# A change to a kernel

A Trainium2 kernel in Tile for eight cores. Each change is traced through the code before it is run; then its result is given, and at the end why.

## The inputs

From the reference program:

~~~python
kernel_name = 'mk_seq_preln_d1_jaxref_r8_f909ba'
_drawn_inputs = setup_float32
def setup_float32(seed: int=0):
    np.random.seed(seed)
    _w = jnp.asarray
    def _L0_attn_setup():
        import jax, jax.numpy as jnp
        import numpy as np
        D_MODEL = 128
        N_HEADS = 16
        D_K = D_MODEL // N_HEADS
        B, S = (4, 256)
        key = jax.random.key(0)
        ks = jax.random.split(key, 9)
        sc = 1.0 / np.sqrt(D_MODEL)
        return {'x': jax.random.normal(ks[0], (B, S, D_MODEL), dtype=jnp.float32), 'Wq': jax.random.normal(ks[1], (D_MODEL, D_MODEL), dtype=jnp.float32) * sc, 'bq': jax.random.normal(ks[2], (D_MODEL,), dtype=jnp.float32) * 0.02, 'Wk': jax.random.normal(ks[3], (D_MODEL, D_MODEL), dtype=jnp.float32) * sc, 'bk': jax.random.normal(ks[4], (D_MODEL,), dtype=jnp.float32) * 0.02, 'Wv': jax.random.normal(ks[5], (D_MODEL, D_MODEL), dtype=jnp.float32) * sc, 'bv': jax.random.normal(ks[6], (D_MODEL,), dtype=jnp.float32) * 0.02, 'Wo': jax.random.normal(ks[7], (D_MODEL, D_MODEL), dtype=jnp.float32) * sc, 'bo': jax.random.normal(ks[8], (D_MODEL,), dtype=jnp.float32) * 0.02}
    _L0_attn_in = _L0_attn_setup()
    def _L0_ffn_setup():
        import jax, jax.numpy as jnp
        import numpy as np
        B, S, D, F, E = (8, 128, 128, 512, 8)
        EPS = 1e-05
        key = jax.random.key(0)
        ks = jax.random.split(key, 4)
        s = 0.02
        return {'input_features': jax.random.normal(ks[0], (B, S, D), jnp.float32), 'centroids': jax.random.normal(ks[1], (E, D), jnp.float32) * 0.1, 'ln_g': jnp.ones((E, D), jnp.float32), 'ln_b': jnp.zeros((E, D), jnp.float32), 'w1': jax.random.normal(ks[2], (E, D, F), jnp.float32) * s, 'b1': jnp.zeros((E, F), jnp.float32), 'w2': jax.random.normal(ks[3], (E, F, D), jnp.float32) * s, 'b2': jnp.zeros((E, D), jnp.float32)}
    _L0_ffn_in = _L0_ffn_setup()
    _d = {'L0_attn_x': _L0_attn_in['x'], 'L0_attn_Wq': _L0_attn_in['Wq'], 'L0_attn_bq': _L0_attn_in['bq'], 'L0_attn_Wk': _L0_attn_in['Wk'], 'L0_attn_bk': _L0_attn_in['bk'], 'L0_attn_Wv': _L0_attn_in['Wv'], 'L0_attn_bv': _L0_attn_in['bv'], 'L0_attn_Wo': _L0_attn_in['Wo'], 'L0_attn_bo': _L0_attn_in['bo'], 'L0_ffn_centroids': _L0_ffn_in['centroids'], 'L0_ffn_ln_g': _L0_ffn_in['ln_g'], 'L0_ffn_ln_b': _L0_ffn_in['ln_b'], 'L0_ffn_w1': _L0_ffn_in['w1'], 'L0_ffn_b1': _L0_ffn_in['b1'], 'L0_ffn_w2': _L0_ffn_in['w2'], 'L0_ffn_b2': _L0_ffn_in['b2']}
    _x0 = _d['L0_attn_x']
    _d['L0_attn_x'] = jax.random.normal(jax.random.fold_in(jax.random.key(0), 1), (4, 1024, 128), dtype=_x0.dtype)
    del _x0
    return _d
def setup_float32(seed=0):
    import zlib
    import numpy as np
    out = dict(_drawn_inputs(seed))
    spreads = {'L0_ffn_ln_g': (1.0, 0.6),
     'L0_ffn_ln_b': (0.0, 2.0),
     'L0_ffn_b1': (0.0, 0.638),
     'L0_ffn_b2': (0.0, 0.1)}
    factors = {'L0_attn_bq': 21.886, 'L0_attn_bk': 64.0}
    for name, (base, spread) in spreads.items():
        noise = np.random.default_rng([zlib.crc32(name.encode()), seed]).standard_normal(out[name].shape)
        drawn = base * np.exp(spread * noise) if base else spread * noise
        out[name] = jnp.asarray(drawn.astype(out[name].dtype))
    for name, factor in factors.items():
        out[name] = (out[name] * factor).astype(out[name].dtype)
    return out
def setup_inputs():
    return {k: jnp.asarray(v).astype(jnp.bfloat16) for k, v in setup_float32(0).items()}
~~~

## The kernel

This version passes the check below.

~~~python
import math
from concourse import mybir
import concourse.bass as bass
from concourse.masks import make_identity
F32 = mybir.dt.float32
BF = mybir.dt.bfloat16
AF = mybir.ActivationFunctionType
OP = mybir.AluOpType
ET = mybir.EngineType
AX = mybir.AxisListType
EPS = 1e-5
NE = 8
BOUND = 64.0
AVG2 = 0.007826805114746094
ONES2 = 1.0019378662109375
def input_shard_spec():
    return {"L0_attn_x": (("core_a", "core_b"), None, None)}
def kernel(tc, ins, outs):
    nc = tc.nc
    out = outs[0]
    x_in = ins["L0_attn_x"]
    with (
        tc.sbuf_pool(name="cst", bufs=1) as cst,
        tc.sbuf_pool(name="pp", bufs=14) as pp,
        tc.sbuf_pool(name="wk", bufs=2) as wk,
        tc.psum_pool(name="ms", bufs=2) as msp,
    ):
        scm = tc.psum_pool(name="sc", bufs=3)
        scp = scm.__enter__()
        C = lambda shape, dt, name: cst.tile(shape, dt, name=name)
        xt = C([128, 2, 2, 2, 128], BF, "xt")
        xtf = xt[:].rearrange("p a h i d -> p (a h i) d")
        xq = C([128, 2, 2, 128], BF, "xq")
        wraw = {n: C([128, 128], BF, "raw" + n) for n in ("Wq", "Wk", "Wv")}
        brow = C([1, 2, 16, 32], BF, "brow")
        bvb = C([128, 16, 8], BF, "bvb")
        wqp = C([128, 16, 32], BF, "wqp")
        wkp = C([128, 16, 32], BF, "wkp")
        zz = C([128, 512], BF, "zz")
        epst = C([128, 1], F32, "epst")
        eps2 = C([128, 1], F32, "eps2")
        mhalf = C([128, 4], F32, "mhalf")
        one1 = C([1, 128], BF, "one1")
        ident = C([128, 128], BF, "ident")
        vaug = C([128, 8, 16, 32], BF, "vaug")
        wop = C([128, 4, 128], BF, "wop")
        gbc = C([128, 128], BF, "gbc")
        b1r = C([128, 512], BF, "b1r")
        avg = C([128, 128], BF, "avg")
        w1 = C([128, NE, 512], BF, "w1")
        w2 = C([128, 4, NE, 128], BF, "w2")
        b2bc = C([128, NE, 128], BF, "b2bc")
        iota8 = C([128, 8], F32, "iota8")
        identf = C([128, 128], F32, "identf")
        ident3 = C([128, 128], BF, "ident3")
        lastr = C([128, 1], F32, "lastr")
        selc = C([128, 8, 128], BF, "selc")
        mln = C([128, NE, 128], BF, "mln")
        w1p = C([128, NE, 512], BF, "w1p")
        gT = C([128, 72], F32, "gT")
        gTb = C([128, 8], BF, "gTb")
        xT = C([128, 1024], BF, "xT")
        QT = C([128, 4, 512], BF, "QT")
        KT = C([128, 4, 1024], BF, "KT")
        KTi = KT[:].rearrange("p g (a n) -> p (g a) n", a=2)
        QTi = QT[:].rearrange("p g (t n) -> p (g t) n", t=4)
        Pd = C([128, 4, 4, 512], BF, "Pd")
        bcol = C([128, 8], F32, "bcol")
        xnb = [C([128, 128], BF, f"xnb{i}") for i in range(2)]
        xbt = C([128, 128], BF, "xbt")
        sq = C([128, 4, 1536], BF, "sq")
        blk = C([128, 4], BF, "blk")
        nm2 = C([128, 2], BF, "nm2")
        flag = C([1, 1], mybir.dt.int32, "flag")
        st = C([128, 8, 6], F32, "st")
        mv = C([128, 8, 2], F32, "mv")
        rstd = C([128, 8], F32, "rstd")
        nmr = C([128, 8], F32, "nmr")
        xh = C([128, 8, 128], BF, "xh")
        with tc.manual_schedule():
            half_pe = nc.tensor.partition_id() % 2
            xv = x_in[0].rearrange("(h p a i) d -> a p h (i d)", h=2, a=2, i=2)
            for a in range(2):
                nc.sync.dma_start(out=xt[:, a].rearrange("p h i d -> p h (i d)"), in_=xv[a])
            for n in ("Wk", "Wq"):
                nc.scalar.dma_start(out=wraw[n][:], in_=ins["L0_attn_" + n][:, :])
            nc.scalar.preload_act_table_set("natural_log_exp_and_others")
            nc.vector.memset(zz[:].bitcast(F32), 0.0)
            nc.vector.memset(brow[:].bitcast(F32), 0.0)
            nc.vector.memset(brow[:, 1, :, 8:9], 1.0)
            nc.sync.dma_start(out=brow[:, 1, :, 0:8], in_=ins["L0_attn_bk"][:].rearrange("(o h d) -> o h d", o=1, d=8))
            nc.sync.dma_start(out=brow[:, 0, :, 0:8], in_=ins["L0_attn_bq"][:].rearrange("(o h d) -> o h d", o=1, d=8))
            nc.sync.dma_start(out=wraw["Wv"][:], in_=ins["L0_attn_Wv"][:, :])
            nc.sync.dma_start(out=bvb[:].rearrange("p h d -> p (h d)"), in_=ins["L0_attn_bv"][:].partition_broadcast(128))
            make_identity(nc, ident[:])
            nc.gpsimd.memset(one1[:], 1.0)
            nc.gpsimd.memset(gbc[:], 0.0)
            nc.gpsimd.memset(b1r[:].bitcast(F32), 0.0)
            nc.gpsimd.memset(avg[:].bitcast(F32), AVG2)
            nc.sync.dma_start(out=gbc[0:8, :], in_=ins["L0_ffn_ln_g"][:, :])
            nc.sync.dma_start(out=gbc[32:40, :], in_=ins["L0_ffn_ln_b"][:, :])
            nc.sync.dma_start(out=gbc[64:72, :], in_=ins["L0_ffn_centroids"][:, :])
            nc.sync.dma_start(out=b1r[0:8, :], in_=ins["L0_ffn_b1"][:, :])
            for e in range(0, NE, 2):
                nc.sync.dma_start(out=w1[:, e:e + 2, :], in_=ins["L0_ffn_w1"][e:e + 2, :, :].rearrange("e d f -> d e f"))
            nc.gpsimd.memset(wop[:], 0.0)
            for j in range(4):
                nc.sync.dma_start(
                    out=wop[32 * j:32 * j + 8, :, :],
                    in_=ins["L0_attn_Wo"][:, :].rearrange("(g j d) m -> j d g m", g=4, j=4)[j],
                )
            nc.sync.dma_start(out=wop[8:9, 0, :], in_=ins["L0_attn_bo"][:].rearrange("(o m) -> o m", o=1))
            nc.sync.dma_start(out=b2bc[:].rearrange("p e m -> p (e m)"), in_=ins["L0_ffn_b2"][:, :].rearrange("e m -> (e m)").partition_broadcast(128))
            for f in range(4):
                nc.sync.dma_start(out=w2[:, f], in_=ins["L0_ffn_w2"][:, f * 128:(f + 1) * 128, :].rearrange("e f m -> f e m"))
            nc.gpsimd.memset(vaug[:].bitcast(F32), ONES2)
            nc.gpsimd.memset(mhalf[:], -0.5)
            nc.gpsimd.tensor_copy(lastr[:], ident[:, 127:128])
            nc.gpsimd.tensor_scalar(ident3[:], ident[:], lastr[:], None, op0=OP.subtract)
            nc.gpsimd.memset(ident3[:, 127:128], 0.0)
            nc.gpsimd.memset(selc[:].bitcast(F32), 0.0)
            nc.gpsimd.tensor_copy(selc[:, :, 127:128].rearrange("k e o -> k (e o)"), ident[:, 0:8])
            nc.gpsimd.tensor_copy(identf[:], ident[:])
            nc.gpsimd.iota(iota8[:], pattern=[[1, 8]], base=0, channel_multiplier=0, allow_small_or_imprecise_dtypes=True)
            for i in range(2):
                nc.gpsimd.memset(xnb[i][:, 127:128], 1.0)
            nc.gpsimd.memset(blk[:], 0.0)
            for j in range(4):
                nc.gpsimd.memset(blk[32 * j:32 * j + 32, j:j + 1], 1.0)
            half_pool = nc.gpsimd.partition_id() % 2
            nc.gpsimd.tensor_copy(xq[:], xt[:, :, bass.ds(half_pool, 1), :, :].rearrange("p a h i d -> p a (h i) d"))
            nc.vector.memset(epst[:], EPS)
            nc.vector.memset(eps2[:], EPS * EPS)
            nc.vector.memset(wkp[:].bitcast(F32), 0.0)
            nc.vector.memset(wqp[:].bitcast(F32), 0.0)
            nc.vector.memset(xbt[:], 1.0)
            def prep_w(dst, n):
                nc.vector.tensor_copy(dst[:, :, 0:8], wraw[n][:].rearrange("p (h d) -> p h d", d=8))
            def stats(i):
                nc.vector.bn_stats(st[:, i, :], xtf[:, i, :])
            def aggr(i):
                nc.vector.bn_aggr(mv[:, i, :], st[:, i, :])
            def norm(i):
                nc.vector.tensor_scalar(xh[:, i, :], xtf[:, i, :], mv[:, i, 0:1], rstd[:, i:i + 1], op0=OP.subtract, op1=OP.mult)
            warm = msp.tile([128, 512], F32, tag="m", name="warm")
            def spin(n, w=512):
                for _ in range(n):
                    nc.tensor.matmul(warm[:, 0:w], zz[:, 0:128], zz[:, 0:w], start=True, stop=True, skip_group_check=True)
            bp = msp.tile([128, 8], F32, tag="m", name="bp")
            spin(10)
            prep_w(wkp, "Wk")
            stats(0)
            stats(1)
            aggr(0)
            stats(2)
            aggr(1)
            stats(3)
            aggr(2)
            aggr(3)
            nc.scalar.activation(rstd[:, 0:4], mv[:, 0:4, 1], AF.Ln, bias=epst[:])
            nc.scalar.activation(rstd[:, 0:4], rstd[:, 0:4], AF.Exp, scale=-0.5)
            prep_w(wqp, "Wq")
            stats(4)
            stats(5)
            nc.vector.scalar_tensor_tensor(nmr[:, 3:4], mv[:, 3:4, 0], -1.0, rstd[:, 3:4], op0=OP.mult, op1=OP.mult)
            for i in range(3):
                norm(i)
            nc.scalar.activation(xh[:, 3, :], xtf[:, 3, :], AF.Identity, scale=rstd[:, 3:4], bias=nmr[:, 3:4])
            tps = [scp.tile([128, 256], BF, tag="s", name="tp") for _ in range(2)]
            for i in range(4):
                nc.tensor.transpose(tps[i // 2][:, (i % 2) * 128:(i % 2 + 1) * 128], xh[:, i, :], ident[:])
            for i in range(8):
                nc.tensor.matmul(bp[:, i:i + 1], brow[:].rearrange("o a h d -> o (a h d)")[:, i * 128:(i + 1) * 128], one1[:, 0:1], start=(i == 0), stop=True, skip_group_check=True)
            spin(2)
            stats(6)
            nc.vector.tensor_copy(xT[:, 0:256], tps[0][:])
            nc.scalar.copy(xT[:, 256:512], tps[1][:])
            nc.vector.tensor_copy(bcol[:], bp[:])
            stats(7)
            for i in range(4, 8):
                aggr(i)
            nc.scalar.activation(rstd[:, 4:8], mv[:, 4:8, 1], AF.Ln, bias=epst[:])
            nc.scalar.activation(rstd[:, 4:8], rstd[:, 4:8], AF.Exp, scale=-0.5)
            wqf = wqp[:].rearrange("p h d -> p (h d)")
            wkf = wkp[:].rearrange("p h d -> p (h d)")
            xTv = xT[:].rearrange("p (a h n) -> p a h n", a=2, h=2)
            def bias_add(dst, src, b):
                nc.vector.tensor_scalar(dst, src, b, None, op0=OP.add)
            def mm_q(t):
                ps = msp.tile([128, 4, 128], F32, tag="m", name="qps")
                for g in range(4):
                    nc.tensor.matmul(ps[:, g, :], wqf[:, g * 128:(g + 1) * 128], xTv[:, t // 2, bass.ds(half_pe, 1), (t % 2) * 128:(t % 2 + 1) * 128], start=True, stop=True)
                return ps
            def add_q(ps, t, g0):
                nc.vector.tensor_tensor(QT[:, g0:4, t * 128:(t + 1) * 128], ps[:, g0:4, :], bcol[:, g0:4].unsqueeze(2).to_broadcast([128, 4 - g0, 128]), op=OP.add)
            qps = mm_q(0)
            kpp = []
            for i in range(2):
                kps = scp.tile([128, 256], F32, tag="s", name="kps")
                nc.tensor.matmul(kps[:], wkf[:, 0:128], xT[:, i * 256:(i + 1) * 256], start=True, stop=True)
                kpp.append(kps)
            bias_add(QT[:, 0, 0:128], qps[:, 0], bcol[:, 0:1])
            bias_add(KT[:, 0, 0:256], kpp[0][:], bcol[:, 4:5])
            nc.scalar.activation(KT[:, 0, 256:512], kpp[1][:], AF.Identity, bias=bcol[:, 4:5])
            kps1 = msp.tile([128, 512], F32, tag="m", name="kps1")
            nc.tensor.matmul(kps1[:], wkf[:, 128:256], xT[:, 0:512], start=True, stop=True)
            add_q(qps, 0, 1)
            bias_add(KT[:, 1, 0:512], kps1[:], bcol[:, 5:6])
        def proj_q(t):
            add_q(mm_q(t), t, 0)
        def proj_k(g, a):
            ps = msp.tile([128, 512], F32, tag="m", name="kps")
            nc.tensor.matmul(ps[:], wkf[:, g * 128:(g + 1) * 128], xT[:, a * 512:(a + 1) * 512], start=True, stop=True)
            bias_add(KT[:, g, a * 512:(a + 1) * 512], ps[:], bcol[:, 4 + g:5 + g])
        def ln_c():
            for i in range(4, 8):
                norm(i)
            tp = msp.tile([128, 512], BF, tag="m", name="tp")
            for i in range(4):
                nc.tensor.transpose(tp[:, i * 128:(i + 1) * 128], xh[:, 4 + i, :], ident[:])
            nc.vector.tensor_copy(xT[:, 512:1024], tp[:])
        def proj_v(a):
            ps = msp.tile([128, 4, 16, 8], F32, tag="m", name="vps")
            for i in range(4):
                nc.tensor.matmul(ps[:, i].rearrange("p h d -> p (h d)"), xT[:, (a * 4 + i) * 128:(a * 4 + i + 1) * 128], wraw["Wv"][:], start=True, stop=True)
            nc.vector.tensor_tensor(
                vaug[:, a * 4:a * 4 + 4, :, 0:8], ps[:],
                bvb[:].unsqueeze(1).to_broadcast([128, 4, 16, 8]), op=OP.add)
        sc_scale = 1.0 / math.sqrt(8.0)
        order = [(0, g, a) for a in range(2) for g in range(4)]
        order += [(t, g, a) for t in range(1, 4) for g in range(4) for a in range(2)]
        P = {}
        def at_g(ap, g):
            if isinstance(g, int):
                return ap[:, g]
            return ap[:, bass.ds(g, 1)].rearrange("p o n -> p (o n)")
        def score_mm(t, g, a, ss=None):
            if ss is None:
                ss = [scp.tile([128, 2, 512], F32, tag="s", name="s") for _ in range(2)]
            for u in range(4):
                for j in range(4):
                    kt = a * 4 + u
                    nc.tensor.matmul(
                        ss[j // 2][:, j % 2, u * 128:(u + 1) * 128],
                        KT[32 * j:32 * j + 32, g, kt * 128:(kt + 1) * 128],
                        QT[32 * j:32 * j + 32, g, t * 128:(t + 1) * 128],
                        start=True, stop=True,
                    )
            return ss
        def score_exp(ss, dst=None):
            if dst is None:
                dst = [pp.tile([128, 2, 512], BF, tag="p", name="p") for _ in range(2)]
            for s, p in zip(ss, dst):
                nc.scalar.activation(p[:], s[:], AF.Exp, scale=sc_scale)
            return dst
        obs = {}
        cur = {}
        def pv_half(t, g, a, ps=None, v=None):
            if a == 0:
                cur["o"] = msp.tile([128, 128], F32, tag="m", name="o")
            o = cur["o"]
            if ps is None:
                ps = P[(t, g, a)]
            for u in range(4):
                for j in range(4):
                    nc.tensor.matmul(
                        o[32 * j:32 * j + 32, :], vaug[:, a * 4 + u, 4 * g + j, :] if v is None else v[:, a * 4 + u, j, :],
                        ps[j // 2][:, j % 2, u * 128:(u + 1) * 128],
                        start=(a == 0 and u == 0), stop=(a == 1 and u == 3),
                    )
            if a == 1:
                attn_norm(t, g, o[:])
        def pv(t, g):
            pv_half(t, g, 0)
            pv_half(t, g, 1)
        def attn_norm(t, g, o):
            if t not in obs:
                obs[t] = wk.tile([128, 4, 128], BF, tag="ob", name="ob")
            ot = wk.tile([128, 4, 32], F32, tag="ot", name="ot")
            nc.vector.transpose(ot[:].rearrange("p a d -> p (a d)"), o)
            rc = wk.tile([128, 4], F32, tag="rc", name="rc")
            nc.vector.reciprocal(rc[:], ot[:, :, 8])
            on = wk.tile([128, 4, 32], BF, tag="on", name="on")
            nc.vector.tensor_tensor(on[:], ot[:], rc[:].unsqueeze(2).to_broadcast([128, 4, 32]), op=OP.mult)
            nc.vector.transpose(at_g(obs[t][:], g), on[:].rearrange("p a d -> p (a d)"))
        def sq_k(g, a):
            nc.gpsimd.tensor_tensor(sq[:, g, 512 + a * 512:1024 + a * 512], KT[:, g, a * 512:(a + 1) * 512], KT[:, g, a * 512:(a + 1) * 512], op=OP.mult)
        def sq_q(g):
            nc.gpsimd.tensor_tensor(sq[:, g, 0:512], QT[:, g, :], QT[:, g, :], op=OP.mult)
        def norms_mm():
            ps = msp.tile([128, 48, 4], F32, tag="m", name="nps")
            for i in range(12):
                for g in range(4):
                    nc.tensor.matmul(ps[:, 4 * i + g, :], sq[:, g, i * 128:(i + 1) * 128], blk[:], start=True, stop=True)
            nc.vector.reduce_max(nm2[:, 0:1], ps[:, 0:16, :], axis=AX.XY)
            nc.vector.reduce_max(nm2[:, 1:2], ps[:, 16:48, :], axis=AX.XY)
        def flag_mm():
            ps = msp.tile([1, 2, 128], F32, tag="m", name="fps")
            for i in range(2):
                nc.tensor.matmul(ps[:, i, :], nm2[:, i:i + 1], ident[:], start=True, stop=True)
            fm = wk.tile([1, 2], F32, tag="fm", name="fm")
            nc.vector.reduce_max(fm[:], ps[:], axis=AX.X)
            nc.vector.tensor_scalar(fm[:, 0:1], fm[:, 0:1], fm[:, 1:2], None, op0=OP.mult)
            nc.vector.tensor_scalar(flag[:], fm[:, 0:1], 8.0 * BOUND * BOUND, None, op0=OP.is_gt)
        def vaugi(i):
            return vaug[:, bass.ds((i % 2) * 4, 4), bass.ds((i // 2) * 4, 4), :]
        def stage(i, t, ng):
            q = wk.tile([128, 128], BF, tag="fq", name="fq")
            k = wk.tile([128, 512], BF, tag="fk", name="fk")
            nc.vector.tensor_copy(q[:], QT[:, bass.ds(i // 2, 1), t * 128:(t + 1) * 128].rearrange("p o n -> p (o n)"))
            nc.vector.tensor_copy(k[:], KTi[:, bass.ds(i, 1), :].rearrange("p o n -> p (o n)"))
            return q, k
        def redo(q, k, dst):
            for j in range(4):
                ps = msp.tile([128, 512], F32, tag="m", name="rs")
                for u in range(4):
                    nc.tensor.matmul(ps[:, u * 128:(u + 1) * 128], k[32 * j:32 * j + 32, u * 128:(u + 1) * 128], q[32 * j:32 * j + 32, :], start=True, stop=True)
                nc.scalar.activation(dst(j), ps[:], AF.Exp, scale=sc_scale)
        def guard(n, ahead):
            rv = nc.values_load(flag[0:1, 0:1], min_val=0, max_val=1)
            with tc.If(rv != 0, preferred_fallthrough_block=True):
                mx = wk.tile([128, 16, 4, 2], F32, tag="mx", name="mx")
                with tc.For_i(0, 16) as i:
                    q = wk.tile([128, 128], BF, tag="fq", name="fq")
                    k = wk.tile([128, 1024], BF, tag="fk2", name="fk2")
                    nc.vector.tensor_copy(q[:], QTi[:, bass.ds(i, 1), :].rearrange("p o n -> p (o n)"))
                    nc.vector.tensor_copy(k[:], KT[:, bass.ds(i // 4, 1), :].rearrange("p o n -> p (o n)"))
                    mi = wk.tile([128, 4, 2], F32, tag="mi", name="mi")
                    for j in range(4):
                        for a in range(2):
                            ps = msp.tile([128, 512], F32, tag="m", name="ms")
                            nc.tensor.matmul(ps[:], q[32 * j:32 * j + 32, :], k[32 * j:32 * j + 32, a * 512:(a + 1) * 512], start=True, stop=True)
                            nc.vector.reduce_max(mi[:, j, a:a + 1], ps[:], axis=AX.X)
                    nc.vector.tensor_copy(mx[:, bass.ds(i, 1), :, :].rearrange("p o j a -> p (o j) a"), mi[:])
                mxb = wk.tile([128, 4, 16], F32, tag="mxb", name="mxb")
                nc.vector.reduce_max(mxb[:], mx[:].rearrange("p i j a -> p j i a"), axis=AX.X)
                mxn = wk.tile([128, 64], BF, tag="mxn", name="mxn")
                nc.vector.tensor_scalar(mxn[:], mxb[:].rearrange("p j i -> p (j i)"), -1.0, None, op0=OP.mult)
                tps = msp.tile([64, 128], BF, tag="m", name="mtp")
                nc.tensor.transpose(tps[:], mxn[:], ident[:])
                mT = wk.tile([64, 128], BF, tag="mT", name="mT")
                nc.vector.tensor_copy(mT[:], tps[:])
                for j in range(4):
                    nc.sync.dma_start(out=QT[32 * j + 8:32 * j + 9, :, :].rearrange("o g (t n) -> o (g t) n", t=4), in_=mT[16 * j:16 * j + 16, :])
                osb = wk.tile([128, 4, 2, 128], F32, tag="osb", name="osb")
                osi = osb[:].rearrange("p g a n -> p (g a) n")
                with tc.For_i(0, 8) as i:
                    q, k = stage(i, 0, 8)
                    v = wk.tile([128, 4, 4, 32], BF, tag="fv", name="fv")
                    nc.vector.tensor_copy(v[:], vaugi(i))
                    fp = wk.tile([128, 4, 512], BF, tag="fp", name="fp")
                    redo(q, k, lambda j: fp[:, j, :])
                    o = msp.tile([128, 128], F32, tag="m", name="o")
                    for u in range(4):
                        for j in range(4):
                            nc.tensor.matmul(o[32 * j:32 * j + 32, :], v[:, u, j, :], fp[:, j, u * 128:(u + 1) * 128], start=(u == 0), stop=(u == 3))
                    nc.vector.tensor_copy(osi[:, bass.ds(i, 1), :].rearrange("p o n -> p (o n)"), o[:])
                for g in range(4):
                    nc.vector.tensor_tensor(osb[:, g, 0, :], osb[:, g, 0, :], osb[:, g, 1, :], op=OP.add)
                    attn_norm(0, g, osb[:, g, 0, :])
                with tc.For_i(0, n) as i:
                    q, k = stage(i, 1, n)
                    fp = wk.tile([128, 4, 512], BF, tag="fp", name="fp")
                    redo(q, k, lambda j: fp[:, j, :])
                    nc.vector.tensor_copy(Pd[:, bass.ds(i, 1), :, :].rearrange("p o j n -> p (o j) n"), fp[:])
                score_mm(*ahead[0], ahead[1])
        def setup_slices():
            def s_gbc():
                ps = msp.tile([128, 128], BF, tag="m", name="gps")
                nc.tensor.transpose(ps[:], gbc[:], ident[:])
                nc.vector.tensor_copy(gT[:], ps[:, 0:72])
                nc.vector.tensor_copy(gTb[:], ps[:, 0:8])
                nc.gpsimd.tensor_tensor(mln[:], ident3[:].unsqueeze(1).to_broadcast([128, NE, 128]), gTb[:].unsqueeze(2).to_broadcast([128, NE, 128]), op=OP.mult)
                nc.gpsimd.tensor_copy(mln[:, :, 127:128].rearrange("p e o -> p (e o)"), gT[:, 32:40])
            yield s_gbc
            for e in range(NE):
                def s_w(e=e):
                    ps = msp.tile([128, 512], F32, tag="m", name="w1ps")
                    nc.tensor.matmul(ps[:], mln[:, e, :], w1[:, e, :], start=True, stop=False)
                    nc.tensor.matmul(ps[:], selc[:, e, :], b1r[:], start=False, stop=True)
                    nc.vector.tensor_copy(w1p[:, e, :], ps[:])
                yield s_w
        evp = [cst.tile([128, 8, 2, 128], BF, name=f"every{a}") for a in range(2)]
        mine = [cst.tile([128, 128], BF, name=f"mine{t}") for t in range(4)]
        tlp = []
        class Post:
            def __init__(self, t, cc, tail=False):
                self.t, self.cc, self.tail = t, cc, tail
            def ps(self, shape, dt, name):
                if self.tail:
                    return tlp[0].tile(shape, dt, tag="t", name=name)
                return msp.tile(shape, dt, tag="m", name=name)
            def outp(self):
                t = self.t
                ps = self.ps([128, 128], F32, "ops")
                for g in range(4):
                    nc.tensor.matmul(ps[:], obs[t][:, g, :], wop[:, g, :], start=(g == 0), stop=(g == 3))
                x1 = wk.tile([128, 128], F32, tag="x1", name="x1")
                nc.vector.tensor_tensor(x1[:], ps[:], xq[:, t // 2, t % 2, :], op=OP.add)
                s6 = wk.tile([128, 6], F32, tag="s6", name="s6")
                nc.vector.bn_stats(s6[:], x1[:])
                m2 = wk.tile([128, 2], F32, tag="m2", name="m2")
                nc.vector.bn_aggr(m2[:], s6[:])
                ve = wk.tile([128, 2], F32, tag="ve", name="ve")
                if self.tail:
                    lv = wk.tile([128, 2], F32, tag="lv", name="lv")
                    r2 = wk.tile([128, 2], F32, tag="r2", name="r2")
                    nc.scalar.activation(lv[:, 1:2], m2[:, 1:2], AF.Ln, scale=1.0 + EPS, bias=eps2[:])
                    nc.scalar.activation(r2[:, 1:2], lv[:, 1:2], AF.Exp, scale=-0.5)
                    nc.scalar.activation(lv[:, 0:1], m2[:, 1:2], AF.Ln, bias=epst[:])
                    nc.scalar.activation(r2[:, 0:1], lv[:, 0:1], AF.Exp, scale=-0.5)
                    xn = wk.tile([128, 128], F32, tag="xn", name="xn")
                    nc.vector.tensor_scalar(xn[:], x1[:], m2[:, 0:1], r2[:, 1:2], op0=OP.subtract, op1=OP.mult)
                nc.vector.tensor_scalar(ve[:, 0:1], m2[:, 1:2], EPS, None, op0=OP.add)
                nc.vector.tensor_scalar(ve[:, 1:2], m2[:, 1:2], 1.0 + EPS, EPS * EPS, op0=OP.mult, op1=OP.add)
                if not self.tail:
                    r2 = wk.tile([128, 2], F32, tag="r2", name="r2")
                    nc.gpsimd.tensor_tensor(r2[:], ve[:], mhalf[:, 0:2], op=OP.pow)
                    xn = wk.tile([128, 128], F32, tag="xn", name="xn")
                    nc.vector.tensor_scalar(xn[:], x1[:], m2[:, 0:1], r2[:, 1:2], op0=OP.subtract, op1=OP.mult)
                xb = xnb[t % 2]
                if not self.tail:
                    nc.gpsimd.tensor_copy(xb[:, 0:127], xn[:, 0:127])
                rho = wk.tile([128, 1], F32, tag="rho", name="rho")
                nc.vector.scalar_tensor_tensor(rho[:], ve[:, 1:2], r2[:, 0:1], r2[:, 1:2], op0=OP.mult, op1=OP.mult)
                xs = wk.tile([128, 128], F32, tag="xs", name="xs")
                ab = wk.tile([128, 2], F32, tag="ab", name="ab")
                nc.vector.tensor_scalar(ab[:, 0:1], r2[:, 0:1], 1.0, None, op0=OP.add)
                nc.vector.scalar_tensor_tensor(ab[:, 1:2], m2[:, 0:1], -1.0, r2[:, 0:1], op0=OP.mult, op1=OP.mult)
                nc.gpsimd.tensor_scalar(xs[:], x1[:], ab[:, 0:1], ab[:, 1:2], op0=OP.mult, op1=OP.add)
                self.xn, self.xs, self.rho, self.xb = xn, xs, rho, xb
            def tr(self):
                if self.tail:
                    ps = self.ps([128, 128], F32, "xbps")
                    nc.tensor.transpose(ps[:], self.xn[:], identf[:])
                    nc.scalar.copy(xbt[0:127, :], ps[0:127, :])
                ps = self.ps([128, 128], F32, "xnps")
                nc.tensor.transpose(ps[:], self.xn[:], identf[:])
                xnf = wk.tile([128, 128], F32, tag="xnf", name="xnf")
                nc.vector.tensor_copy(xnf[:], ps[:])
                self.xnf = xnf
            def route(self):
                t = self.t
                ps = self.ps([128, 8], F32, "afps")
                nc.tensor.matmul(ps[:], self.xnf[:], gT[:, 64:72], start=True, stop=True)
                af = wk.tile([128, 8], F32, tag="af", name="af")
                nc.vector.tensor_copy(af[:], ps[:])
                m8 = wk.tile([128, 8], F32, tag="m8", name="m8")
                i8 = wk.tile([128, 8], mybir.dt.uint32, tag="i8", name="i8")
                nc.vector.max_with_indices(out_max=m8[:], out_indices=i8[:], in_=af[:])
                i0 = wk.tile([128, 1], F32, tag="i0", name="i0")
                nc.vector.tensor_copy(i0[:], i8[:, 0:1])
                oh = wk.tile([128, 8], BF, tag="oh", name="oh")
                nc.vector.tensor_scalar(oh[:], iota8[:], i0[:], None, op0=OP.is_equal)
                if not self.tail:
                    dm = wk.tile([128, NE, 128], BF, tag="dm", name="dm")
                    nc.gpsimd.tensor_tensor(dm[:], ident[:].unsqueeze(1).to_broadcast([128, NE, 128]), oh[:].unsqueeze(2).to_broadcast([128, NE, 128]), op=OP.mult)
                    self.dm = dm
                z = wk.tile([128, 1], F32, tag="z", name="z")
                nc.vector.tensor_scalar(z[:], m8[:, 0:1], self.rho[:], -80.0, op0=OP.mult, op1=OP.max)
                ez = wk.tile([128, 1], F32, tag="ez", name="ez")
                nc.scalar.activation(ez[:], z[:], AF.Exp, scale=-1.0)
                nc.vector.tensor_scalar(ez[:], ez[:], 1.0, None, op0=OP.add)
                nc.vector.reciprocal(ez[:], ez[:])
                am = wk.tile([128, 8], F32, tag="am", name="am")
                nc.vector.tensor_scalar(am[:], oh[:], ez[:], None, op0=OP.mult)
                self.am = am
                if self.tail:
                    return
                bt = wk.tile([128, NE, 128], F32, tag="bt", name="bt")
                nc.gpsimd.tensor_tensor(bt[:], b2bc[:], am[:].unsqueeze(2).to_broadcast([128, NE, 128]), op=OP.mult)
                nc.gpsimd.tensor_add(bt[:, 0:4, :], bt[:, 0:4, :], bt[:, 4:8, :])
                nc.gpsimd.tensor_add(bt[:, 0:2, :], bt[:, 0:2, :], bt[:, 2:4, :])
                nc.gpsimd.tensor_add(bt[:, 0, :], bt[:, 0, :], bt[:, 1, :])
                nc.gpsimd.tensor_add(self.xs[:], self.xs[:], bt[:, 0, :])
            def xm(self, q):
                if q == 0:
                    self.xmt = wk.tile([128, NE, 128], BF, tag="xm", name="xm")
                    self.ht = wk.tile([128, 4, 128], BF, tag="ht", name="ht")
                ps = self.ps([128, 4, 128], F32, "xmps")
                nc.tensor.matmul(ps[:], self.xb[:], self.dm[:, 4 * q:4 * q + 4, :], start=True, stop=True)
                (nc.scalar.copy if self.tail else nc.vector.tensor_copy)(self.xmt[:, 4 * q:4 * q + 4, :], ps[:])
            def h(self, f, n=1):
                ps = self.ps([128, n, 128], F32, "hps")
                for i in range(n):
                    for e in range(NE):
                        nc.tensor.matmul(ps[:, i, :], w1p[:, e, (f + i) * 128:(f + i + 1) * 128], self.xmt[:, e, :], start=(e == 0), stop=(e == NE - 1))
                if self.tail:
                    nc.scalar.activation(self.ht[:, f:f + n, :], ps[:], AF.Relu)
                else:
                    nc.vector.tensor_scalar(self.ht[:, f:f + n, :], ps[:], 0.0, None, op0=OP.max)
            def hh(self, q):
                self.h(2 * q, 2)
            def y(self, q, n=2):
                ps = self.ps([128, n, 128], F32, "yps")
                for f in range(4):
                    nc.tensor.matmul(ps[:], self.ht[:, f, :], w2[:, f, 2 * q:2 * q + n, :], start=(f == 0), stop=(f == 3))
                if not self.tail:
                    self.comb(ps, 2 * q, n)
                    return
                yt = wk.tile([128, n, 128], F32, tag="yt", name="yt")
                for i in range(n):
                    e = 2 * q + i
                    nc.scalar.activation(yt[:, i, :], ps[:, i, :], AF.Copy, scale=self.am[:, e:e + 1])
                if q == 0:
                    nc.gpsimd.tensor_add(yt[:, 0, :], yt[:, 0, :], self.xs[:])
                    self.yt = yt
                    return
                nc.gpsimd.tensor_add(self.yt[:], self.yt[:], yt[:])
                if q == 3:
                    nc.gpsimd.tensor_add(mine[self.t][:], self.yt[:, 0, :], self.yt[:, 1, :])
                    self.send()
            def yy(self, q):
                self.y(2 * q, 4)
            def comb(self, ps, e0, n):
                for i in range(n):
                    e = e0 + i
                    dst = mine[self.t] if e == NE - 1 else self.xs
                    nc.vector.scalar_tensor_tensor(dst[:], ps[:, i, :], self.am[:, e:e + 1], self.xs[:], op0=OP.mult, op1=OP.add)
                if e0 + n == NE:
                    self.send()
            def send(self):
                cc, t = self.cc, self.t
                ev = evp[t // 2]
                cc.remote_dma_broadcast_einops(ev[:, :, t % 2, :], mine[t][:], remote_sem=cc.sems[t], repeat="R p f -> S p R f")
                if t % 2 == 1:
                    for i in (t - 1, t):
                        cc.wait_inc(cc.sems[i], 16, acquire=[ev[:, :, i % 2, :]])
                    nc.sync.dma_start(out=oview[:, 0:4, t - 1:t + 1, :], in_=ev[:, 0:4])
                    (nc.scalar if t == 3 else nc.sync).dma_start(out=oview[:, 4:8, t - 1:t + 1, :], in_=ev[:, 4:8])
            def dense(self, p2):
                hts = {}
                def hd(e):
                    ps = self.ps([128, 4, 128], F32, "hps")
                    for f in range(4):
                        nc.tensor.matmul(ps[:, f, :], w1p[:, e, f * 128:(f + 1) * 128], xbt[:], start=True, stop=True)
                    ht = wk.tile([128, 4, 128], BF, tag=f"hd{e}", name="hd")
                    if e in (2, 4):
                        nc.vector.tensor_scalar(ht[:], ps[:], 0.0, None, op0=OP.max)
                    else:
                        nc.scalar.activation(ht[:], ps[:], AF.Relu)
                    hts[e] = ht
                def yd(e0, n):
                    ps = self.ps([128, n, 128], F32, "yps")
                    nc.tensor.matmul(ps[:], avg[:], b2bc[:, e0:e0 + n, :], start=True, stop=False, skip_group_check=True)
                    for i in range(n):
                        e = e0 + i
                        for f in range(4):
                            nc.tensor.matmul(ps[:, i, :], hts[e][:, f, :], w2[:, f, e, :], start=False, stop=(f == 3), skip_group_check=True)
                    for i in range(n):
                        e = e0 + i
                        if e == 1:
                            nc.vector.tensor_scalar(acc[1][:], ps[:, i, :], self.am[:, e:e + 1], None, op0=OP.mult)
                        else:
                            nc.vector.scalar_tensor_tensor(acc[e % 2][:], ps[:, i, :], self.am[:, e:e + 1], acc[e % 2][:], op0=OP.mult, op1=OP.add)
                    if e0 + n == NE:
                        nc.vector.tensor_tensor(mine[self.t][:], acc[0][:], acc[1][:], op=OP.add)
                        self.send()
                acc = [self.xs, wk.tile([128, 128], F32, tag="acc1", name="acc1")]
                for e in range(5):
                    hd(e)
                p2.y(2)
                hd(5)
                hd(6)
                p2.y(3)
                hd(7)
                yd(0, 2)
                yd(2, 2)
                yd(4, 2)
                yd(6, 1)
                yd(7, 1)
        oview = out[:, :, :].rearrange("b (h p t) d -> p (b h) t d", h=2, t=4)
        with tc.collective(replica_groups=[list(range(8))], shared_outs=[e[:] for e in evp], sems=4) as cc:
            with tc.manual_schedule(engines={ET.PE, ET.Activation}):
                todo = {k: [] for k in range(0, 40)}
                def at(k, *fns):
                    todo[k].extend(fns)
                L = lambda f, *a: (lambda: f(*a))
                at(0, L(proj_k, 2, 0), L(sq_k, 0, 0), L(sq_k, 1, 0))
                at(1, L(proj_k, 3, 0), L(sq_k, 2, 0))
                at(2, ln_c, L(sq_k, 3, 0))
                at(3, L(proj_k, 0, 1), L(proj_k, 1, 1), L(sq_k, 0, 1), L(sq_k, 1, 1))
                at(4, L(proj_k, 2, 1), L(proj_k, 3, 1), L(sq_k, 2, 1), L(sq_k, 3, 1))
                at(5, L(proj_v, 0), L(proj_v, 1))
                at(6, L(proj_q, 1), L(proj_q, 2))
                at(7, L(proj_q, 3), *[L(sq_q, g) for g in range(4)])
                sl = list(setup_slices())
                at(8, sl[0])
                at(9, norms_mm)
                at(10, flag_mm)
                GUARD = 11
                for g in range(4):
                    todo[6 + g].insert(0, L(pv, 0, g))
                    for t in range(1, 4):
                        todo[8 * t + 2 * g + 3].insert(0, L(pv, t, g))
                posts = [Post(t, cc) for t in range(3)] + [Post(3, cc, True)]
                def place(b, plan):
                    for k, names in plan.items():
                        for nm in names.split():
                            p, nm = posts[int(nm[0])], nm[1:]
                            f = getattr(p, nm.rstrip("0123456789"))
                            at(b + k, L(f, int(nm[-1])) if nm[-1].isdigit() else f)
                for e, k in enumerate([10, 11, 12, 13, 14, 14, 15, 16]):
                    at(k, sl[1 + e])
                place(0, {11: "0outp", 13: "0tr", 14: "0route", 16: "0xm0", 17: "0xm1",
                          18: "0hh0 1outp", 20: "0hh1 1tr", 21: "1route", 22: "0yy0", 23: "1xm0", 24: "0yy1 1xm1",
                          25: "1h0", 26: "2outp 1h1", 27: "1h2", 28: "2tr 1h3 2route", 29: "1y0", 30: "1y1 1y2", 31: "1y3"})
                S = {}
                def tick(k):
                    if k not in S:
                        S[k] = score_mm(*order[k])
                    dst = [Pd[:, k - 8, 2 * i:2 * i + 2, :] for i in range(2)] if 8 <= k <= GUARD else None
                    P[order[k]] = score_exp(S[k], dst)
                    if k == GUARD:
                        S[k + 1] = score_mm(*order[k + 1])
                        guard(k - 7, (order[k + 1], S[k + 1]))
                    for fn in todo[k]:
                        fn()
                with tc.manual_schedule(engines={ET.DVE}):
                    for k in range(0, 6):
                        tick(k)
                for k in range(6, 32):
                    tick(k)
            p2, p3 = posts[2], posts[3]
            scm.__exit__(None, None, None)
            with tc.psum_pool(name="tl", bufs=6) as tl, tc.manual_schedule(engines={ET.PE}):
                tlp.append(tl)
                p2.tail = True
                pv_half(3, 3, 0)
                pv_half(3, 3, 1)
                p2.xm(0)
                p2.xm(1)
                p3.outp()
                for f in range(4):
                    p2.h(f)
                p2.y(0)
                p3.tr()
                p2.y(1)
                p3.route()
                p3.dense(p2)
~~~

## The check

Each version is built for the chip and then run in the instruction-level simulator with its race detector on. The run must end, and the outputs must be finite and agree with the reference within bounds. A version can fail by a data race, a semaphore race, a deadlock, NaN or inf, wrong values, a read of memory that it has not written, or a refusal by the build. The simulator fills memory that was never written with NaN and refuses most reads of bytes that still belong to an earlier tile. Tile gives a tile its slot at its first write; tiles of one tag take their slots in the order in which the code first writes them, while other ready work may be reordered; a deadlock over slots is found when the kernel is built. The race detector takes semaphore waits and drains, with what follows from them, as order. Queue order serves between TensorE's matmuls and transposes, except in the row-tile case below; on another engine it does not order a compute instruction's write after an earlier compute instruction's read, whatever the distance. It also counts as data races, when nothing orders them, two engines on one PSUM bank and 32-partition quadrant, reads included; two matmuls from different row tiles of one tiling mode into one bank and quadrant; and two Pool instructions in which different Q7 cores both read or both write the same 16 partitions, the cores being counted from each operand's start partition. A wait on an engine's compute instruction covers its earlier compute instructions. Most reads of SBUF or PSUM bytes last written under another tensor's name are refused, padding included.

## Change 1, to the kernel above

~~~diff
--- before.py
+++ after.py
@@ -40,6 +40,7 @@
         epst = C([128, 1], F32, "epst")
         eps2 = C([128, 1], F32, "eps2")
         mhalf = C([128, 4], F32, "mhalf")
+        inve = C([128, 1], F32, "inve")
         one1 = C([1, 128], BF, "one1")
         ident = C([128, 128], BF, "ident")
         vaug = C([128, 8, 16, 32], BF, "vaug")
@@ -115,6 +116,7 @@
                 nc.sync.dma_start(out=w2[:, f], in_=ins["L0_ffn_w2"][:, f * 128:(f + 1) * 128, :].rearrange("e f m -> f e m"))
             nc.gpsimd.memset(vaug[:].bitcast(F32), ONES2)
             nc.gpsimd.memset(mhalf[:], -0.5)
+            nc.gpsimd.memset(inve[:], math.exp(-1.0))
             nc.gpsimd.tensor_copy(lastr[:], ident[:, 127:128])
             nc.gpsimd.tensor_scalar(ident3[:], ident[:], lastr[:], None, op0=OP.subtract)
             nc.gpsimd.memset(ident3[:, 127:128], 0.0)
@@ -286,7 +288,7 @@
         def sq_k(g, a):
             nc.gpsimd.tensor_tensor(sq[:, g, 512 + a * 512:1024 + a * 512], KT[:, g, a * 512:(a + 1) * 512], KT[:, g, a * 512:(a + 1) * 512], op=OP.mult)
         def sq_q(g):
-            nc.gpsimd.tensor_tensor(sq[:, g, 0:512], QT[:, g, :], QT[:, g, :], op=OP.mult)
+            (nc.gpsimd if g < 2 else nc.vector).tensor_tensor(sq[:, g, 0:512], QT[:, g, :], QT[:, g, :], op=OP.mult)
         def norms_mm():
             ps = msp.tile([128, 48, 4], F32, tag="m", name="nps")
             for i in range(12):
@@ -378,7 +380,7 @@
                     ps = msp.tile([128, 512], F32, tag="m", name="w1ps")
                     nc.tensor.matmul(ps[:], mln[:, e, :], w1[:, e, :], start=True, stop=False)
                     nc.tensor.matmul(ps[:], selc[:, e, :], b1r[:], start=False, stop=True)
-                    nc.vector.tensor_copy(w1p[:, e, :], ps[:])
+                    (nc.vector if e < 2 else nc.gpsimd).tensor_copy(w1p[:, e, :], ps[:])
                 yield s_w
         evp = [cst.tile([128, 8, 2, 128], BF, name=f"every{a}") for a in range(2)]
         mine = [cst.tile([128, 128], BF, name=f"mine{t}") for t in range(4)]
@@ -459,7 +461,10 @@
                 z = wk.tile([128, 1], F32, tag="z", name="z")
                 nc.vector.tensor_scalar(z[:], m8[:, 0:1], self.rho[:], -80.0, op0=OP.mult, op1=OP.max)
                 ez = wk.tile([128, 1], F32, tag="ez", name="ez")
-                nc.scalar.activation(ez[:], z[:], AF.Exp, scale=-1.0)
+                if self.tail:
+                    nc.scalar.activation(ez[:], z[:], AF.Exp, scale=-1.0)
+                else:
+                    nc.gpsimd.tensor_tensor(ez[:], inve[:], z[:], op=OP.pow)
                 nc.vector.tensor_scalar(ez[:], ez[:], 1.0, None, op0=OP.add)
                 nc.vector.reciprocal(ez[:], ez[:])
                 am = wk.tile([128, 8], F32, tag="am", name="am")
@@ -581,11 +586,10 @@
                 at(2, ln_c, L(sq_k, 3, 0))
                 at(3, L(proj_k, 0, 1), L(proj_k, 1, 1), L(sq_k, 0, 1), L(sq_k, 1, 1))
                 at(4, L(proj_k, 2, 1), L(proj_k, 3, 1), L(sq_k, 2, 1), L(sq_k, 3, 1))
+                sl = list(setup_slices())
                 at(5, L(proj_v, 0), L(proj_v, 1))
-                at(6, L(proj_q, 1), L(proj_q, 2))
+                at(6, L(proj_q, 1), L(proj_q, 2), sl[0])
                 at(7, L(proj_q, 3), *[L(sq_q, g) for g in range(4)])
-                sl = list(setup_slices())
-                at(8, sl[0])
                 at(9, norms_mm)
                 at(10, flag_mm)
                 GUARD = 11
@@ -600,7 +604,7 @@
                             p, nm = posts[int(nm[0])], nm[1:]
                             f = getattr(p, nm.rstrip("0123456789"))
                             at(b + k, L(f, int(nm[-1])) if nm[-1].isdigit() else f)
-                for e, k in enumerate([10, 11, 12, 13, 14, 14, 15, 16]):
+                for e, k in enumerate([8, 9, 10, 11, 12, 13, 14, 15]):
                     at(k, sl[1 + e])
                 place(0, {11: "0outp", 13: "0tr", 14: "0route", 16: "0xm0", 17: "0xm1",
                           18: "0hh0 1outp", 20: "0hh1 1tr", 21: "1route", 22: "0yy0", 23: "1xm0", 24: "0yy1 1xm1",
~~~

### Trace

1. The diff, hunk by hunk.
- Hunk 1 adds a constant `inve`, [128, 1] F32, in pool `cst`: 4 bytes per partition before padding.
- Hunk 2 fills it: `nc.gpsimd.memset(inve[:], math.exp(-1.0))`.
- Hunk 3 moves `sq_q(2)` and `sq_q(3)` from Pool to DVE; all operands are `sq` and `QT`, in SBUF.
- Hunk 4 turns the copy of `w1ps` into `w1p[:, e, :]` into `(nc.vector if e < 2 else nc.gpsimd).tensor_copy(w1p[:, e, :], ps[:])`. It touches PSUM tag "m" (pool `ms`, 2 bufs) and `w1p`.
- Hunk 5 computes `ez` for posts 0 to 2 by `pow` on Pool; the tail post keeps the Exp on ScalarE.
- Hunk 6 moves `sl = list(setup_slices())` up and places `sl[0]` at tick 6 instead of 8.
- Hunk 7 places the eight `s_w` slices at ticks 8 to 15 instead of 10, 11, 12, 13, 14, 14, 15, 16.

2. Hunks 1 and 2: who writes `inve` before its read? The memset covers all 128 partitions and the single column, in the prologue. The first read is in `0route` at tick 14, by Pool. Both are Pool instructions on the same partitions per core, and Tile records the dependency. The value is exp(-1) = 0.36788 in F32. The allocation grows `cst` by a padded 32 bytes or so; the exact total of the pools is not worth forming for that growth. This place closes on the memset line.

3. Hunk 3: does DVE accept the operands of `sq_q(2)`? The output is `sq[:, 2, 0:512]`, BF, and both inputs are `QT[:, 2, :]`, [128, 512] BF in SBUF, both starting at partition 0. So the two inputs start in the same quadrant and the instruction is not an A of the two-Vector hang rule. The data of `QT[:, 2, :]` come from `add_q` at t = 0 and from `proj_q(1)`, `proj_q(2)` at tick 6 and `proj_q(3)` at tick 7, the last listed before the `sq_q` calls in `todo[7]`. The reader `norms_mm` at tick 9 follows. Tick 7 lies outside the DVE manual schedule (`for k in range(6, 32)`), so Tile orders DVE by its recorded dependencies. The engine changes, not the region, so nothing else reads differently.

4. Hunk 4: which memory does the new Pool copy read? In `s_w`, `ps = msp.tile([128, 512], F32, tag="m", name="w1ps")`, and `msp` is `tc.psum_pool(name="ms", bufs=2)`. So `ps` is a PSUM bank: 512 × 4 = 2048 bytes per partition.

By hand: e = 0 at tick 8 and e = 1 at tick 9 evaluate `e < 2` as true, and the copy goes to `nc.vector`, as before. For e = 2 at tick 10 the expression picks `nc.gpsimd`, and the instruction is a Pool `tensor_copy` whose source is `ps[:]` in PSUM and whose destination is `w1p[:, 2, :]` in SBUF. The same holds for e = 3 to 7 at ticks 11 to 15; six copies in all.

Is a Pool read of PSUM permitted? The Trainium skill's page on PSUM says that GpSimd can neither read nor write PSUM, that it has no PSUM ports, and that a GpSimd operation with a PSUM operand fails the BIR verifier of the compiler back end. The engine is named explicitly here, so no automatic engine choice can redirect the copy to DVE or ScalarE; the choice is a Python conditional on e, evaluated while tracing.

5. Could the six copies be skipped? `sl = list(setup_slices())` collects the nine closures, s_gbc plus eight s_w. `for e, k in enumerate([8, 9, 10, 11, 12, 13, 14, 15])` puts `sl[1 + e]` into `todo[k]`, and `tick(k)` runs `for fn in todo[k]: fn()` for every k up to 31. Each closure binds its own e by `def s_w(e=e)`. The copy for e = 2 is therefore traced on every build, at no run-time condition. The illegal operand is certain.

6. Do the other Pool instructions of the kernel show that Pool might read PSUM? Existing `nc.gpsimd` calls take `xt`, `ident`, `QT`, `KT`, `gT`, `gTb`, `b2bc`, `x1`, `xn`, `yt` and similar, all from `cst` or `wk`, which are SBUF pools. In `s_gbc` the PSUM tile `gps` is first evacuated by `nc.vector.tensor_copy(gT[:], ps[:, 0:72])`, and only then does Pool touch `gT`. None of them is a Pool access to PSUM.

7. Hunk 5: is `nc.gpsimd.tensor_tensor(ez[:], inve[:], z[:], op=OP.pow)` sound? The operands are [128, 1] F32 in SBUF. `r2` already uses Pool `pow` with [128, 2] operands. The value is (e^-1)^z = e^-z, equal to the removed `scale=-1.0` Exp; z is floored at -80, so the result is at most about 5.5e34, finite in F32, and 1 is added and the reciprocal taken. The base is positive, so no NaN arises. The following DVE add on `ez` waits by Tile's dependency on Pool. This place is arithmetically equivalent.

8. Hunk 6: are the inputs of `s_gbc` ready at tick 6? It reads `gbc` and `ident`, loaded in the prologue, and writes `gT`, `gTb`, `mln`. `ident3` is built in the prologue by Pool. PE order in manual schedule: the transpose now follows `proj_q(2)` at tick 6; the slot of tag "m" is released by DVE copies which depend on nothing later. The DMAs into `gbc` are awaited by dependency. The first reader of `mln` is tick 8, after tick 6.

9. Hunk 7: is every `w1p` slice written before its reader? The first reader is `0hh0` at tick 18, and the last write is traced at tick 15. At tick 11 the call to `guard` precedes the slices of that tick, so the slice for e = 3 comes after the guard. The slots of "m" rotate through two banks in code order with each tile evacuated in its own closure. The order alone raises nothing; the pool pressure does not change kind.

10. Weighing. Hunks 1, 2, 3, 5, 6 and 7 leave no fault. Hunk 4 names Pool for a copy out of PSUM in six slices, and an operand that the engine cannot reach is met at the build, before any run-time value or ordering could matter. The forecast is that the build refuses the first such copy, at e = 2 in `tensor_copy(w1p[:, e, :], ps[:])`.

Verdict before the run: the build refuses it (chance of passing: 2 in 100).

### Result

The version was refused by the build.

~~~text
ValueError: I-858 (InstTensorCopy): ins[0], tensor 'w1ps_855', is in PSUM, which the Pool engine (nc.gpsimd) cannot read or write, and the compiler refuses it. Issue this instruction on nc.vector or nc.scalar, or give it a tensor in SBUF
~~~

## Trying a fix

Step 4 of the trace found this fault. The message's `w1ps_855` is the tile `w1ps` of `s_w`, and its I-858 is a Pool `InstTensorCopy` reading that tile as `ins[0]`, the copy that the conditional sends to `nc.gpsimd` from e = 2 on.

~~~diff
--- before.py
+++ after.py
@@ -381,5 +381,5 @@
                     nc.tensor.matmul(ps[:], mln[:, e, :], w1[:, e, :], start=True, stop=False)
                     nc.tensor.matmul(ps[:], selc[:, e, :], b1r[:], start=False, stop=True)
-                    (nc.vector if e < 2 else nc.gpsimd).tensor_copy(w1p[:, e, :], ps[:])
+                    nc.vector.tensor_copy(w1p[:, e, :], ps[:])
                 yield s_w
         evp = [cst.tile([128, 8, 2, 128], BF, name=f"every{a}") for a in range(2)]
~~~

With all eight copies on `nc.vector`, no Pool instruction has a PSUM operand. The earlier slices, the split of `sq_q` and the Pool `pow` stay. The patch adds no tile or byte. The risk left is a fault that the build error hid: slot order in the two `m` banks around ticks 6 to 15, or the `pow` form. Every `w1ps` is emptied in its own closure and `r2` already uses the same `pow`, so a pass is likely. Chance of passing: 92 in 100.

The patched version passed the check.

The run confirms that the build refused only the Pool copy out of PSUM and that, with it on DVE, the version passes in the simulator; it was not run on a chip. The patch cures the fault. It gives up one part of the change, moving six `w1p` copies off DVE. `nc.scalar` would be another engine for them, which the message offers too. The `sq_q` split, the Pool `pow` and the earlier slices passed together; none was tested alone.

## Why change 1 failed

The deciding rule is the Trainium skill's, in its page on PSUM: GpSimd has no PSUM port, and an operand there fails verification. Before the change the copy was `nc.vector.tensor_copy(w1p[:, e, :], ps[:])` for all eight e, and that choice of engine protected it, since DVE may read PSUM.

On a chip. The build refuses this version, so no program exists and nothing reaches a chip.

The trace in hindsight. The forecast was right, and by the true cause. Step 4 decided it, by following `ps` to the pool `msp` and the engine choice to Pool; step 5 showed that the copies are traced on every build. The refusal settles only the PSUM operand, and the message gives no e, so that the copy refused was that of e = 2 is likely, not shown. The patched version keeps the `sq_q` move, the Pool `pow` and the earlier slices, and its pass supports the closings in steps 3 and 7 to 9.

To carry over. When a change moves a copy or other compute instruction to Pool, trace each operand back to the pool that allocated it; one from a PSUM pool is refused, even when only some values of a Python conditional select Pool.
